# A change to a kernel

A Trainium2 kernel in raw Bass. Each change is traced through the code before it is run; then its result is given, and at the end why.

## The inputs

From the reference program:

~~~python
kernel_name = 'mk_macaron_d2_jaxref_r8_0cad33'
~~~

The reference program's inputs, by name, type and shape:

~~~text
L0_attn_x: float32 [4, 256, 512]
L0_attn_wq: float32 [512, 512]
L0_attn_wk: float32 [512, 128]
L0_attn_wv: float32 [512, 128]
L0_attn_wo: float32 [512, 512]
L0_ffn_gate_w: float32 [8, 512]
L0_ffn_base_w: float32 [512, 512]
L0_ffn_base_b: float32 [512]
L0_ffn_lora_A: float32 [8, 16, 512]
L0_ffn_lora_B: float32 [8, 512, 16]
L1_attn_in_proj_w: float32 [18560, 512]
L1_attn_conv_w: float32 [10240, 1, 4]
L1_attn_conv_b: float32 [10240]
L1_attn_dt_bias: float32 [128]
L1_attn_D: float32 [128]
L1_attn_norm_w: float32 [8192]
L1_attn_out_proj_w: float32 [512, 8192]
L1_ffn_W_gate: float32 [1376, 512]
L1_ffn_W_up: float32 [1376, 512]
L1_ffn_W_down: float32 [512, 1376]
~~~

## The kernel

This version passes the check below. Parts that the changes do not touch are left out, as marked.

~~~python
from contextlib import ExitStack
import numpy as np
import concourse.bass as bass
from concourse import mybir
ALU = mybir.AluOpType
ACT = mybir.ActivationFunctionType
F32 = mybir.dt.float32
F32R = mybir.dt.float32r
BF16 = mybir.dt.bfloat16
AX = mybir.AxisListType
P = 128
B, S, D = 4, 256, 512
# ... lines 13 to 21 left out
NF = -(-F // P)
MH, MP, NG, NST = 128, 64, 8, 128
INTER = MH * MP
TPG = INTER // NG // P
# ... lines 26 to 35 left out
def build(nc, x_in, w0_in, b0_in, lb_in, wqkv_in, wo_in, fa_in, fb_in, ma_in, mb_in, dtw_in, chp_in, cst_in, out):
# ... lines 37 to 128 left out
    gt = place("gt", [P, 2, NT * P], F32)
# ... lines 130 to 143 left out
    sq = place("sq", [P, NT * P], F32)
    sqt = place("sqt", [P, 512], F32)
# ... lines 146 to 196 left out
    m_y, m_yx, m_yg, m_yhi, m_ylo, m_sq, m_ss, m_out, m_osum = (
        sem(n) for n in ("m_y", "m_y_skip", "m_y_gated", "m_y_hi", "m_y_lo", "m_sq", "m_sumsq", "m_out_product",
                         "m_out_summed"))
    m_sqt = sem("m_square")
# ... lines 201 to 212 left out
    B0G = 2 * NF
    B0F = B0G + NG * TPG
# ... lines 215 to 218 left out
    FREE = 2
# ... lines 220 to 246 left out
    def conv_acc(g, c):
        n = conv_index(g, c)
        if n == 0 or n == 1:
            return sq[:, 512 * n:512 * n + 512]
        if n == 2:
            return sqt[:, :]
        if n == 3 or n == 4:
            return gt[:, 1, 512 * (n - 3):512 * (n - 3) + 512]
# ... lines 255 to 270 left out
    def _(sp):
# ... lines 272 to 294 left out
        def load_B(n, src, g=0, per=0):
# ... lines 296 to 298 left out
            elif m >= B0G or per:
                sp.wait_ge(m_out, g * (NT * per // 2) + OB + NT * ((m - B0G) // 2 + 1))
# ... lines 301 to 314 left out
        def mamba_B(i, g):
            src = mb_in[g * TPG + i] if isinstance(g, int) else mb_in[bass.ds(g * TPG + i, 1)].squeeze(0)
            load_B(B0G + i, src, g, TPG)
# ... lines 318 to 369 left out
    def _(pool):
# ... lines 371 to 385 left out
        nc.gpsimd.tensor_scalar(bh[:, :], bh[:, :], 0.5, None, ALU.mult).then_inc(const_b, 1)
        pool.wait_ge(const_b, 1)
        def bias(i, k):
            for t in range(NT + AHEAD - 3):
# ... lines 390 to 398 left out
                if i == 1 and 1 <= t <= 4:
                    lo_A(t - 1)
                if i == 1 and t == 5:
                    lo_B(0)
        bias(0, 0)
        nc.gpsimd.memset(kBD[0][:, :, :, :, :].bitcast(F32), 0.0).then_inc(pads, 1)
        def key_lo(b, j):
            rows = slice(32 * j, 32 * j + 32)
            kk = kBD[b % 2]
            pool.wait_ge(a_kh, 4 * b + j + 1)
            if b or j:
                pool.wait_ge(a_kl, 4 * b + j)
            if b:
                pool.wait_ge(a_p, 16 * (b - 1) + j + 4)
            else:
                pool.wait_ge(pads, 2)
            nc.gpsimd.tensor_tensor(kk[rows, 1, :, j, :], kT[rows, :, b * S:(b + 1) * S],
                                    kk[rows, 0, :, j, :].bitcast(F32), ALU.subtract).then_inc(a_kl, 1)
        layer_rstd(1, 4)
        layer_rstd(1, 5)
        for t in range(NT):
            pool.wait_ge(a_qh, t + 1)
            nc.gpsimd.tensor_tensor(qk[:, t % 2, 0:NH, HD:2 * HD].bitcast(F32R), qs[:, t % 2, :, :],
                                    qk[:, t % 2, 0:NH, 0:HD], ALU.subtract).then_inc(a_ql, 1)
            if AHEAD + 2 <= t + 3 < NT:
                layer_rstd(1, t + 3)
            if t >= 4:
                pool.wait_ge(a_ql, t + 1)
                key_lo(0, t - 4)
                pool.wait_ge(a_kl, t - 3)
        pool.wait_ge(a_proj, NT)
        nc.gpsimd.memset(kBD[1][:, :, :, :, :].bitcast(F32), 0.0).then_inc(pads, 1)
        for n in range(16 * B):
            b, s = n // 16, n % 16
            nk = 1 + s // 8
            pool.wait_ge(a_rc, n + 1)
            if s == 0:
                pool.wait_ge(a_kl, 4)
            elif b + 1 < B and 4 <= s < 8:
                pool.wait_ge(a_kl, 4 * (b + 1) + s - 3)
            sl = probs(n)[:, 0:nk, :, :].rearrange("p c j k -> p j c k")
            r = rc[:, n % RS, :].unsqueeze(2).unsqueeze(3).to_broadcast([P, 4, nk, P])
            nc.gpsimd.tensor_tensor(sl, sl, r, ALU.mult).then_inc(a_p, 1)
            if b + 1 < B and 3 <= s < 7:
                key_lo(b + 1, s - 3)
        def lo_A(n, g=0, per=0):
            pool.wait_ge(A_hi, g * per + n + 1)
            slot = n % SLOTA
            nc.gpsimd.tensor_tensor(wAl[:, slot, :], rawA[:, slot, :], wAh[:, slot, :].bitcast(F32),
                                    ALU.subtract).then_inc(A_lo, 1)
        def lo_B(n, g=0, per=0):
            pool.wait_ge(B_hi, g * per + n + 1)
            slot = n % SLOTB
            nc.gpsimd.tensor_tensor(wBl[:, slot, :], rawB[:, slot, :], wBh[:, slot, :].bitcast(F32),
                                    ALU.subtract).then_inc(B_lo, 1)
        for t in range(3):
            layer_rstd(2, t)
        bias(1, 2)
        def swiglu(i, k, a0, b0):
            steps = ln_steps(i, k)
            layer_rstd(k, AHEAD)
            layer_rstd(k, AHEAD + 1)
            for s in range(2 * NF):
                if s + 2 < 2 * NF or i == 0:
                    lo_A(a0 + 2 * (s + 2))
                    lo_A(a0 + 2 * (s + 2) + 1)
                if s + 1 < 2 * NF:
                    lo_B(b0 + s + 1)
                if s == NF and i == 0:
                    layer_rstd(k + 1, 0)
                    layer_rstd(k + 1, 1)
                if s in steps:
                    kn, t = steps[s]
                    if t % 4 < 2:
                        layer_rstd(kn, t + 2)
        swiglu(0, 3, 0, 0)
        lo_A(A0M + 4)
        lo_A(A0M + 5)
        for t in range(AHEAD, NT):
            layer_rstd(4, t)
# ... lines 479 to 495 stand in the diff
            nc.gpsimd.tensor_tensor(rstd[:, :], ss[:, :], cst[:, C_POW:C_POW + NT],
                                    ALU.pow).then_inc(m_rstd, 1)
        def step(v, g, last=False, first=False):
            for i in step_tiles(v, last):
                lo_A(A0G + i, g, NA_G)
            if v % 2 == 1:
                lo_B(B0G + v + 1, g, TPG)
                lo_B(B0G + v + 2, g, TPG)
            if v == 0 and not first:
                rstd_of(g - 1)
            square(v, g, 0)
            square(v, g, 1)
        def last_rstd(p):
            pool.wait_ge(m_var, NG + p + FREE)
            tiles = slice(4 * p, 4 * p + 4)
            nc.gpsimd.tensor_tensor(rstd[:, tiles], ss[:, tiles], cst[:, C_POW:C_POW + 4],
                                    ALU.pow).then_inc(m_rstd, 1)
        def finish():
            for u in range(4):
                lo_A(A0F + u)
            lo_B(B0F)
            square(TPG - 1, NG - 1, 0)
            last_rstd(0)
            square(TPG - 1, NG - 1, 1)
            for t in range(AHEAD):
                layer_rstd(5, t)
            last_rstd(1)
        lo_A(A0G + 5)
        pool.sem_inc(m_sq, FREE)
        pool.sem_inc(m_var, FREE)
        pool.sem_inc(m_rstd, FREE)
        step(0, 0, first=True)
        step(1, 0)
        for g in range(NG - 1):
            for v in range(2, TPG):
                step(v, g)
            step(0, g + 1)
            step(1, g + 1)
        for v in range(2, TPG - 1):
            step(v, NG - 1, last=True)
        finish()
        swiglu(1, 5, A0F, B0F)
    @block.scalar
    def _(act):
        def layer_hi(k, t, bank):
            act.wait_ge(ln_tp, 8 * k + t + 1)
            nc.scalar.activation(xTh[:, :, t * P:(t + 1) * P], ps[:, bank, :].rearrange("p (k t) -> p k t", k=KC),
                                 ACT.Copy).then_inc(ln_hi, 1)
        def normalise(k, t):
            a, n = t % 2, 8 * k + t
            act.wait_ge(ln_shift, SHIFTS[k] + t + 1)
            if n >= 2:
                act.wait_ge(ln_tp, n - 1)
            nc.scalar.activation(work[:, a, :], x[:, t, :], ACT.Identity, bias=bsh[:, a:a + 1],
                                 scale=brs[:, a:a + 1]).then_inc(ln_norm, 1)
        def w0_split(kc):
            act.wait_ge(w0_s[kc], 16)
            nc.scalar.activation(w0h[:, kc, :], w0raw[:, kc, :], ACT.Copy).then_inc(w0_hi, 1)
        def attention_constants():
            nc.scalar.activation(identb[:, :], ident, ACT.Copy).then_inc(act_step, 1)
            for j in range(4):
                nc.scalar.activation(negb[:, j, :], cst[:, C_NEG:C_NEG + P], ACT.Copy).then_inc(act_step, 1)
        w0_split(0)
        normalise(0, 0)
        w0_split(1)
        layer_hi(0, 0, 1)
        w0_split(2)
        w0_split(3)
        normalise(0, 1)
        act.wait_ge(lb_s, 16)
        nc.scalar.activation(lbh[:, :], lb_raw[:, :], ACT.Copy).then_inc(wres_hi, 1)
        def hi_A(n, g=0, per=0):
            act.wait_ge(rawA_s[n % SLOTA], g * (16 * per // SLOTA) + after_slot_fill(n, SLOTA))
            nc.scalar.activation(wAh[:, n % SLOTA, :], rawA[:, n % SLOTA, :], ACT.Copy).then_inc(A_hi, 1)
        def hi_B(n, g=0, per=0):
            act.wait_ge(rawB_s[n % SLOTB], g * (16 * per // SLOTB) + after_slot_fill(n, SLOTB))
            nc.scalar.activation(wBh[:, n % SLOTB, :], rawB[:, n % SLOTB, :], ACT.Copy).then_inc(B_hi, 1)
        def experts(i, k):
            if i == 1:
                normalise(k, 0)
                normalise(k, 1)
                layer_hi(k, 0, 1)
            for t in range(NT + AHEAD - 1):
                layer_hi(*ln_tile(k, t + 1), 1)
                if t + 2 < NT + AHEAD:
                    normalise(*ln_tile(k, t + 2))
                if 0 <= t - 1 < NT:
                    n = 8 * i + t - 1
                    act.wait_ge(l0_lwt, n + 1)
                    if n >= 2:
                        act.wait_ge(l0_lora, n - 1)
                    nc.scalar.activation(lwTh[:, n % 2, :], ps[:, 0, 0:P], ACT.Copy).then_inc(l0_lwhi, 1)
                if 0 <= t < NT:
                    act.wait_ge(l0_max, 8 * i + t + 1)
                    nc.scalar.activation(e2[:, t % 2, :], v8[:, t % 2, 0:1], ACT.Exp, bias=v8[:, t % 2, 1:2],
                                         scale=-1.0).then_inc(l0_exp, 1)
                if i == 0 and t == 1:
                    attention_constants()
                if i == 0 and t == 2:
                    act.wait_ge(wq_s, 16)
                    nc.scalar.activation(wqh[:, :, :], wqraw[:, :, :], ACT.Copy).then_inc(wres_hi, 1)
                if i == 0 and t == 4:
                    act.wait_ge(wo_s, 16)
                    nc.scalar.activation(woh[:, :, :], worh[:, :, :], ACT.Copy).then_inc(wres_hi, 1)
                if i == 1 and 1 <= t <= 4:
                    hi_A(t - 1)
                if i == 1 and t == 5:
# ... lines 603 to 676 left out
                if s + 1 < 2 * NF:
                    hi_B(b0 + s + 1)
                act.wait_ge(f_gu, 2 * n + 1)
                if n >= 2:
                    act.wait_ge(f_h, n - 1)
                nc.scalar.activation(gs[:, n % 2, :], ps[:, 2 * (n % 2), :], ACT.Silu).then_inc(f_g, 1)
                if s in steps:
                    layer_hi(*steps[s], 2 - 2 * (n % 2))
                act.wait_ge(f_h, n + 1)
                if s >= 2:
                    act.wait_ge(m_out, DN[i] + s - 1)
                nc.scalar.activation(hh[:, n % 2, :], hs[:, n % 2, :], ACT.Copy).then_inc(f_hh, 1)
        act.wait_ge(l0_lora, 2 * NT)
        act.wait_ge(chp_s, 16)
        swiglu(0, 3, 0, 0)
        def fetch_params(slot, g):
            if isinstance(g, int):
                px, pbc = chp[:, g * TPG * PX:(g + 1) * TPG * PX], chp[:, CP_BC + g * 2 * PBC:CP_BC + (g + 1) * 2 * PBC]
            else:
                px = chp[:, bass.ds(g * (TPG * PX), TPG * PX)]
                pbc = chp[:, bass.ds(g * (2 * PBC) + CP_BC, 2 * PBC)]
            nc.scalar.activation(gpar[:, slot, 0:TPG * PX], px, ACT.Copy).then_inc(m_par, 1)
            nc.scalar.activation(gpar[:, slot, TPG * PX:], pbc, ACT.Copy).then_inc(m_par, 1)
        def fetch_starts(to, g, n):
            heads = slice(2 * TPG * g, 2 * TPG * g + n) if isinstance(g, int) else bass.ds(g * (2 * TPG), n)
            nc.scalar.activation(to[:, :, :], ctok[:, :, heads], ACT.Copy).then_inc(m_par, 1)
        def param(slot, tile, which):
            at = TPG * PX + tile * PBC + which if tile < 2 else (tile - 2) // 2 * PX + which
            return gpar[:, slot, at:at + 1]
        def conv_start(g, c, slot):
            n = conv_index(g, c)
            act.wait_ge(m_in, chunk_count(g, c))
            if n >= 6:
                act.wait_ge(m_conv, n - 1)
            elif n == 5:
                act.wait_ge(ln_tp, 40)
            nc.scalar.activation(conv_acc(g, c), ps[:, chunk_bank(g, c), :], ACT.Identity,
                                 bias=param(slot, c // 2, 4),
                                 scale=param(slot, c // 2, 3)).then_inc(m_acc, 1)
        def conv_silu(g, c):
            tile, half = c // 2, slice(512 * (c % 2), 512 * (c % 2) + 512)
            act.wait_ge(m_tap, 3 * conv_index(g, c) + 3)
            if tile < 2:
                dst = (bT, cT)[tile][:, half]
                if not (isinstance(g, int) and g == 0):
                    act.wait_ge(m_cb, g * B)
            else:
                v = (tile - 2) // 2
                dst = xc[:, v % 2, half]
                if not (isinstance(g, int) and g * TPG + v < 2):
                    act.wait_ge(m_yg, 2 * (g * TPG + v - 1) + FREE)
            nc.scalar.activation(dst, conv_acc(g, c), ACT.Silu).then_inc(m_conv, 1)
        def gate_silu(g, c):
            v = (c // 2 - 2) // 2
            act.wait_ge(m_in, chunk_count(g, c))
            if not (isinstance(g, int) and g * TPG + v < 2):
                act.wait_ge(m_ylo, 2 * (g * TPG + v - 1) + FREE)
                act.wait_ge(m_sq, 2 * (g * TPG + v - 1) + FREE)
            nc.scalar.activation(gt[:, v % 2, 512 * (c % 2):512 * (c % 2) + 512], ps[:, chunk_bank(g, c), :],
                                 ACT.Silu).then_inc(m_gate, 1)
        def spans(v, g, p):
            k = g * TPG + v
            if k == 0:
                act.wait_ge(m_first[p], 48)
            else:
                act.wait_ge(m_rows[v % 2], 16 * (k // 2 + v % 2))
            for h in range(2):
                for t in range(4 * p, 4 * p + 4):
                    start = ctok[:, t, h:h + 1] if k == 0 else gc1[:, t, h:h + 1] if v == 0 else gc0[:, t, 2 * v + h:2 * v + h + 1]
                    last = nc.scalar.activation(eb[:, v % 2, h, t, :], eb[:, v % 2, h, t, :], ACT.Relu, bias=start,
                                                scale=-1.0)
            last.then_inc(m_neg, 1)
        def decay_exp(v, g, p):
            act.wait_ge(m_neg, 2 * (g * TPG + v) + p + 1)
            e = eb[:, v % 2, :, 4 * p:4 * p + 4, :].rearrange("p h t q -> p h (t q)")
            nc.scalar.activation(e, e, ACT.Exp, scale=-1.0).then_inc(m_exp, 1)
        def y_hi(g, v, p):
            k = g * TPG + v
            act.wait_ge(m_yg, 2 * k + p + 1 + FREE)
            act.wait_ge(m_out, g * (NT * TPG // 2) + OB + NT * (v // 2) - 4 + 4 * p)
# ... lines 757 to 762 stand in the diff
            gate = [c for c in todo if c not in conv]
            slot = 0
            tiles = step_tiles(v, last)
            if v == 0:
                act.wait_ge(m_yhi, 2 * g * TPG + FREE)
            for i in tiles[:len(tiles) // 2]:
                hi_A(A0G + i, g, NA_G)
            if v == 0:
                fetch_params(0, g)
                fetch_starts(gc0, g, 2 * TPG)
                act.wait_ge(m_par, 6 * (g + 1) + 3)
            elif v == TPG - 1:
                slot = 1
                fetch_params(1, g + 1)
                fetch_starts(gc1, g + 1, 2)
                act.wait_ge(m_par, 6 * (g + 1) + 6)
            vn = next_step(v, g)
            conv_start(gn, conv[0], slot)
            spans(*vn, 0)
            conv_start(gn, conv[1], slot)
            for i in tiles[len(tiles) // 2:]:
                hi_A(A0G + i, g, NA_G)
            if len(conv) > 2:
                conv_silu(gn, conv[0])
                conv_start(gn, conv[2], slot)
# ... lines 788 to 794 stand in the diff
                conv_start(gn, conv[5], slot)
                spans(*vn, 1)
                conv_silu(gn, conv[4])
                conv_silu(gn, conv[5])
            else:
                spans(*vn, 1)
# ... lines 801 to 809 stand in the diff
            if v % 2 == 1:
                hi_B(B0G + v + 1, g, TPG)
                hi_B(B0G + v + 2, g, TPG)
        def finish():
            for u in range(4):
# ... lines 815 to 821 stand in the diff
                layer_hi(5, t - 1, YBANK[(t - 1) % 2])
            layer_hi(5, AHEAD - 1, YBANK[(AHEAD - 1) % 2])
        def dt_act(p, i):
            cols = slice(512 * p, 512 * p + 512)
            if i == 0:
                act.wait_ge(m_dtp, p + 1)
                nc.scalar.activation(dts[:, 0, cols], ps[:, (3, 6)[p], :], ACT.Identity,
                                     bias=chp[:, CP_DT:CP_DT + 1]).then_inc(m_dts, 1)
                return
            act.wait_ge(m_dts, 4 * p + i)
            if i == 1:
                nc.scalar.activation(dts[:, 1, cols], dts[:, 0, cols], ACT.Abs).then_inc(m_dts, 1)
            elif i == 2:
                nc.scalar.activation(dts[:, 2, cols], dts[:, 1, cols], ACT.Exp, scale=-1.0).then_inc(m_dts, 1)
            else:
                nc.scalar.activation(dts[:, 1, cols], dts[:, 2, cols], ACT.Ln, bias=1.0).then_inc(m_dts, 1)
        def dt_tokens(p):
            act.wait_ge(m_dtt, p + 1)
            nc.scalar.activation(dtt[:, 4 * p:4 * p + 4, :], ps[:, (7, 6)[p], :].rearrange("p (t h) -> p t h", t=4),
                                 ACT.Copy).then_inc(m_dttok, 1)
        def running_sums(p):
            act.wait_ge(m_cst, p + 1)
            nc.scalar.activation(csf[:, 4 * p:4 * p + 4, :], ps[:, 4, :].rearrange("p (t l) -> p t l", t=4),
                                 ACT.Copy).then_inc(m_csf, 1)
        def token_sums(p):
            act.wait_ge(m_ctt, p + 1)
            nc.scalar.activation(ctok[:, 4 * p:4 * p + 4, :], ps[:, 7, :].rearrange("p (t h) -> p t h", t=4),
                                 ACT.Copy).then_inc(m_ctok, 1)
        def end_decay(p):
            act.wait_ge(m_end, p + 1)
            nc.scalar.activation(wdt[:, 2 * p:2 * p + 2, :],
                                 ps[:, YBANK[p], 0:2 * P].rearrange("p (b h) -> p b h", b=2), ACT.Exp).then_inc(m_u, 1)
        def first_exp(p):
            e = eb[:, 0, :, NT + 2 * p:NT + 2 * p + 2, :].rearrange("p h t q -> p h (t q)")
            nc.scalar.activation(e, e, ACT.Exp)
            decay_exp(0, 0, p)
        fetch_params(1, 0)
        act.wait_ge(m_par, 2)
        conv_start(0, 0, 1)
        hi_A(A0M + 4)
        hi_A(A0M + 5)
        layer_hi(4, 4, 4)
        dt_act(0, 0)
        dt_act(0, 1)
        layer_hi(4, 5, 5)
        dt_act(0, 2)
        conv_start(0, 2, 1)
        layer_hi(4, 6, 4)
        layer_hi(4, 7, 5)
        dt_act(0, 3)
        conv_start(0, 4, 1)
        hi_B(B0G)
        hi_B(B0G + 1)
        dt_tokens(0)
        dt_act(1, 0)
        dt_act(1, 1)
        dt_act(1, 2)
        running_sums(0)
        dt_act(1, 3)
        conv_start(0, 1, 1)
        conv_start(0, 3, 1)
        dt_tokens(1)
        token_sums(0)
        conv_silu(0, 0)
        conv_silu(0, 2)
        conv_start(0, 5, 1)
        running_sums(1)
        conv_silu(0, 4)
        conv_silu(0, 1)
        conv_silu(0, 3)
        gate_silu(0, 6)
        token_sums(1)
        spans(0, 0, 0)
        conv_silu(0, 5)
        gate_silu(0, 7)
        hi_A(A0G + 5)
        end_decay(0)
        end_decay(1)
        first_exp(0)
        spans(0, 0, 1)
# ... lines 902 to 918 left out
    def _(dve):
# ... lines 920 to 933 left out
        def layer_norm(k, t):
# ... lines 935 to 938 left out
            nc.vector.tensor_scalar(work[:, s, :], x[:, t, :], bmv[:, s, 0:1], brs[:, s:s + 1],
                                    ALU.subtract, ALU.mult).then_inc(ln_norm, 1)
        def shift(k, t):
# ... lines 942 to 945 left out
            nc.vector.tensor_scalar(bsh[:, a:a + 1], bmv[:, a, 0:1], brs[:, a:a + 1], -1.0, ALU.mult,
                                    ALU.mult).then_inc(ln_shift, 1)
# ... lines 948 to 962 left out
        def experts(i, k):
# ... lines 964 to 988 left out
            for t in range(NT + AHEAD - 1):
# ... lines 990 to 994 left out
                if 0 <= t - 2 < NT:
# ... lines 996 to 998 left out
                    nc.vector.scalar_tensor_tensor(out=x[:, m, 0:HALF0], in0=ps[:, 2 + m % 3, 0:HALF0], scalar=0.5,
                                                   in1=x[:, m, 0:HALF0], op0=ALU.mult, op1=ALU.add)
                    nc.vector.scalar_tensor_tensor(out=x[:, m, HALF0:D], in0=ps[:, 5 + m % 3, 0:D - HALF0], scalar=0.5,
                                                   in1=x[:, m, HALF0:D], op0=ALU.mult,
# ... lines 1003 to 1008 left out
                if 0 <= t < NT:
# ... lines 1010 to 1019 left out
                    nc.vector.tensor_scalar(dn[:, s, 0:1], e2[:, s, :], 1.0, 0.5, ALU.add, ALU.mult)
                    link(nc.vector.tensor_scalar(oh[:, s, 1, :], iota, i8f[:, s, 1:2], e2[:, s, :],
                                                 ALU.is_equal, ALU.mult))
# ... lines 1023 to 1026 left out
                    nc.vector.scalar_tensor_tensor(
# ... lines 1028 to 1030 left out
                        op0=ALU.mult, op1=ALU.mult).then_inc(l0_lw, 1)
        dve.wait_ge(cst_in_s, 16)
        experts(0, 0)
        def rope(t):
# ... lines 1035 to 1042 left out
            for m, (h0, nh) in enumerate(((0, 24), (24, 16))):
# ... lines 1044 to 1047 left out
                nc.vector.tensor_tensor(t1, src, cos.unsqueeze(1).to_broadcast([P, nh, HD]), ALU.mult)
                for o in range(2):
                    last = nc.vector.tensor_tensor(
                        rs[:, h0:h0 + nh, 8 * o:8 * o + 8], src[:, :, 8 - 8 * o:16 - 8 * o],
                        sin[:, 8 * o:8 * o + 8].unsqueeze(1).to_broadcast([P, nh, 8]), ALU.mult)
# ... lines 1053 to 1059 left out
        def attention():
# ... lines 1061 to 1079 left out
            for n in range(N + LAG + 4):
                if n < N:
# ... lines 1082 to 1089 left out
                    nc.vector.tensor_scalar(nm[:, n % 2, :], mx[:, n % 2, :], -HD ** -0.5, None,
                                            ALU.mult).then_inc(a_nm, 1)
# ... lines 1092 to 1116 left out
        def swiglu(i, k):
# ... lines 1118 to 1123 left out
            for s in range(2 * NF):
# ... lines 1125 to 1132 left out
                nc.vector.tensor_tensor(hs[:, n % 2, :], ps[:, 2 * (n % 2) + 1, :], gs[:, n % 2, :],
                                        ALU.mult).then_inc(f_h, 1)
# ... lines 1135 to 1149 left out
                if s % NF == NF - 1 and (i, s) != (0, 2 * NF - 1):
                    dve.wait_ge(m_out, DN[i] + s + 1)
                    for q in range(4):
                        t = 4 * (s // NF) + q
                        nc.vector.scalar_tensor_tensor(out=x[:, t, :], in0=ps[:, 4 + q, :], scalar=0.5, in1=x[:, t, :],
                                                       op0=ALU.mult, op1=ALU.add).then_inc(x_new, 1)
# ... lines 1156 to 1166 left out
        def taps(g, c, which=(1, 2, 3)):
# ... lines 1168 to 1170 left out
            for j in which:
# ... lines 1172 to 1175 left out
                nc.vector.scalar_tensor_tensor(out=acc[:, :, j:S], in0=src[:, :, 0:S - j],
                                               scalar=param(g, c // 2, 3 - j), in1=acc[:, :, j:S],
                                               op0=ALU.mult, op1=ALU.add).then_inc(m_tap, 1)
        def mask_cb(g, b):
# ... lines 1180 to 1182 left out
            nc.vector.tensor_tensor(cbD[:, 2 * b:2 * b + 2, :], same, tri.unsqueeze(1).to_broadcast([P, 2, P]), ALU.mult)
            nc.vector.tensor_copy(cbO[:, b, :], ps[:, bank, P:2 * P]).then_inc(m_cbm, 1)
        def scale_x(v, g, p):
# ... lines 1186 to 1189 left out
            nc.vector.tensor_tensor(xdt[:, 4 * p:4 * p + 4, :].rearrange("p t (h d) -> p t h d", h=2), src,
                                    dtt[:, 4 * p:4 * p + 4, h].unsqueeze(3).to_broadcast([P, 4, 2, MP]), ALU.mult)
            nc.vector.tensor_tensor(xo[:, 2 * p:2 * p + 2, :].rearrange("p t (h d) -> p t h d", h=2), src[:, 0:4:2],
                                    wdt[:, 2 * p:2 * p + 2, h].unsqueeze(3).to_broadcast([P, 2, 2, MP]),
                                    ALU.mult).then_inc(m_xdt, 1)
        def decay_off(v, g, p):
# ... lines 1196 to 1205 left out
            nc.vector.tensor_tensor(e, e, w.unsqueeze(1).to_broadcast([P, 2, 2 * P]), ALU.mult)
        def decay(v, g, p):
# ... lines 1208 to 1210 left out
            nc.vector.tensor_tensor(e, e, w.unsqueeze(1).to_broadcast([P, 2, 4 * P]), ALU.mult).then_inc(m_s, 1)
        def skip(g, v, p):
            k = 2 * (g * TPG + v) + p
            half = slice(512 * p, 512 * p + 512)
            dve.wait_ge(m_y, k + 1 + FREE)
            nc.vector.scalar_tensor_tensor(out=xc[:, v % 2, half], in0=xc[:, v % 2, half],
                                           scalar=param(g, 2 + 2 * v, 5), in1=ps[:, YBANK[p], :], op0=ALU.mult,
                                           op1=ALU.add).then_inc(m_yx, 1)
        def gate(g, v, p):
            k = 2 * (g * TPG + v) + p
            half = slice(512 * p, 512 * p + 512)
            dve.wait_ge(m_yx, k + 1 + FREE)
            dve.wait_ge(m_gate, k + 1)
            nc.vector.tensor_tensor(gt[:, v % 2, half], xc[:, v % 2, half], gt[:, v % 2, half],
                                    ALU.mult).then_inc(m_yg, 1)
        def y_lo(g, v, p):
            half = slice(512 * p, 512 * p + 512)
            dve.wait_ge(m_yhi, 2 * (g * TPG + v) + p + 1 + FREE)
            nc.vector.scalar_tensor_tensor(out=yTl[:, v % 2, half], in0=gt[:, v % 2, half],
                                           scalar=param(g, 2 + 2 * v, 6), in1=yTh[:, v % 2, half].bitcast(F32),
                                           op0=ALU.mult, op1=ALU.subtract).then_inc(m_ylo, 1)
        def update(g, t):
# ... lines 1233 to 1235 left out
            nc.vector.scalar_tensor_tensor(out=x[:, t, :], in0=oacc[:, t, :], scalar=rstd[:, t:t + 1],
                                           in1=x[:, t, :], op0=ALU.mult, op1=ALU.add).then_inc(x_new, 1)
# ... lines 1238 to 1250 left out
        def mean_square(g, bank):
            dve.wait_ge(m_ss, g + 1 + FREE)
            nc.vector.tensor_scalar(ss[:, :], ps[:, bank, 0:NT], 1.0 / GROUP, EPS, ALU.mult,
                                    ALU.add).then_inc(m_var, 1)
        def last_mean_square(p):
            dve.wait_ge(m_ss, NG + p + FREE)
            nc.vector.tensor_scalar(ss[:, 4 * p:4 * p + 4], ps[:, SBANK[p], 0:4], 1.0 / GROUP, EPS, ALU.mult,
# ... lines 1258 to 1337 left out
        def add_down(t):
            nc.vector.scalar_tensor_tensor(out=x[:, t, :], in0=ps[:, t, :], scalar=0.5, in1=x[:, t, :],
                                           op0=ALU.mult, op1=ALU.add).then_inc(x_new, 1)
# ... lines 1341 to 1347 left out
        def decay_rate(p):
            dve.wait_ge(m_dttok, p + 1)
            rows = slice(4 * p, 4 * p + 4)
            nc.vector.tensor_tensor(dA[:, rows, :], dtt[:, rows, :],
                                    cst[:, C_A:C_A + MH].unsqueeze(1).to_broadcast([P, 4, MH]),
                                    ALU.mult).then_inc(m_dA, 1)
        def end_weights(p):
            dve.wait_ge(m_u, p + 1)
            nc.vector.tensor_tensor(wdt[:, 2 * p:2 * p + 2, :], wdt[:, 2 * p:2 * p + 2, :],
                                    dtt[:, 4 * p:4 * p + 4:2, :], ALU.mult).then_inc(m_wdt, 1)
# ... lines 1358 to 1387 left out
        dve.sem_inc(m_yg, FREE)
# ... lines 1389 to 1413 left out
    def _(pe):
# ... lines 1415 to 1432 left out
        def experts(i, k):
# ... lines 1434 to 1449 left out
            for t in range(-1, NT + AHEAD - 1):
# ... lines 1451 to 1453 left out
                if 0 <= t < NT:
# ... lines 1455 to 1462 left out
                    for n, (a, w, kc) in enumerate(passes):
# ... lines 1464 to 1475 left out
                        for half in range(2):
                            last = mm(ps[:, (2, 5)[half] + t % 3, 0:HALF0], a[kc],
                                      w[:, kc, half * HALF0:(half + 1) * HALF0], n == 0, n == len(passes) - 1)
# ... lines 1479 to 1583 left out
        def swiglu(i, k, a0, b0):
# ... lines 1585 to 1590 left out
            for s in range(2 * NF + 1):
                n = 2 * NF * i + s
                if s < 2 * NF:
                    half = s // NF
                    if s % NF == 0:
                        pe.wait_ge(ln_lo, 8 * k + 4 + 4 * half)
# ... lines 1597 to 1601 left out
                    for u in range(2):
# ... lines 1603 to 1605 left out
                        cols = slice(512 * half, 512 * half + 512)
# ... lines 1607 to 1628 left out
        def in_chunk(g, c):
            tile, half = c // 2, c % 2
# ... lines 1631 to 1654 left out
            cols = slice(512 * half, 512 * half + 512)
# ... lines 1656 to 1698 left out
        def out_products(v, g, half):
            k, j = g * TPG + v, v // 2
            nb = [(B0G + v - 1) % SLOTB, (B0G + v) % SLOTB]
            if half == 0:
                pe.wait_ge(B_lo, B0G + g * TPG + v + 1)
            pe.wait_ge(m_ylo, 2 * k + half + 1 + FREE)
            for t in range(4 * half, 4 * half + 4):
# ... lines 1706 to 1720 left out
        def sum_squares(g, bank):
            pe.wait_ge(m_sq, 2 * TPG * (g + 1) + FREE)
            pe.wait_ge(m_osum, 32 * g + 24 + 6 + FREE)
            for t in range(NT):
                last = mm(ps[:, bank, t:t + 1], sq[:, t * P:(t + 1) * P], ones, True, True)
# ... lines 1726 to 1749 left out
        def last_out(t, vs):
            cols = slice(t * P, (t + 1) * P)
            nb = [(B0G + v) % SLOTB for v in vs]
            return product(ps[:, FBANK[t], :], [yTh[:, v % 2, cols] for v in vs], [yTl[:, v % 2, cols] for v in vs],
                           [wBh[:, q, :] for q in nb], [wBl[:, q, :] for q in nb], vs[0] == TPG - 2, vs[-1] == TPG - 1)
        def last_squares(p):
            pe.wait_ge(m_sq, 2 * TPG * NG - 1 + p + FREE)
# ... lines 1757 to 1760 left out
            for t in range(4):
                last = mm(ps[:, SBANK[p], t:t + 1], sq[:, (4 * p + t) * P:(4 * p + t + 1) * P], ones, True, True)
            last.then_inc(m_ss, 1)
        def finish():
            g, v = NG - 1, TPG - 1
            k, osum = g * TPG + v, 32 * (NG - 1) + 24 + FREE
            pe.wait_ge(B_lo, B0G + k)
# ... lines 1768 to 1779 left out
            pe.wait_ge(B_lo, B0G + k + 1)
# ... lines 1781 to 1943 left out
~~~

## The check

Each version is built for the chip and then run in the instruction-level simulator with its race detector on. The run must end, and the outputs must be finite and agree with the reference within bounds. A version can fail by a data race, a semaphore race, a deadlock, NaN or inf, wrong values, a read of memory that it has not written, or a refusal by the build. The simulator fills memory that was never written with NaN and refuses most reads of bytes that still belong to an earlier tile.

## Change 1, to the kernel above

~~~diff
--- before.py
+++ after.py
@@ -479,17 +479,13 @@
         lo_B(B0G)
         lo_B(B0G + 1)
         def square(v, g, p):
-            pool.wait_ge(m_yg, 2 * (g * TPG + v) + p + 1 + FREE)
             half = slice(512 * p, 512 * p + 512)
-            y = gt[:, v % 2, half]
+            pool.wait_ge(m_sqt, 2 * (g * TPG + v) + p + 1)
             if v == 0:
                 pool.wait_ge(m_ss, g + FREE)
-                nc.gpsimd.tensor_tensor(sq[:, half], y, y, ALU.mult).then_inc(m_sq, 1)
+                nc.gpsimd.tensor_copy(sq[:, half], sqt[:, :]).then_inc(m_sq, 1)
             else:
-                k = g * 2 * (TPG - 1) + 2 * (v - 1) + p + 1
                 pool.wait_ge(m_sq, 2 * (g * TPG + v) + p + FREE)
-                nc.gpsimd.tensor_tensor(sqt[:, :], y, y, ALU.mult).then_inc(m_sqt, 1)
-                pool.wait_ge(m_sqt, k)
                 nc.gpsimd.tensor_tensor(sq[:, half], sq[:, half], sqt[:, :], ALU.add).then_inc(m_sq, 1)
         def rstd_of(g):
             pool.wait_ge(m_var, g + 1 + FREE)
@@ -757,6 +753,11 @@
             half = slice(512 * p, 512 * p + 512)
             nc.scalar.activation(yTh[:, v % 2, half], gt[:, v % 2, half], ACT.Copy,
                                  scale=param(0, 2 + 2 * v, 6)).then_inc(m_yhi, 1)
+        def y_square(g, v, p):
+            k = 2 * (g * TPG + v) + p
+            act.wait_ge(m_yg, k + 1 + FREE)
+            act.wait_ge(m_sq, k + FREE)
+            nc.scalar.activation(sqt[:, :], gt[:, v % 2, 512 * p:512 * p + 512], ACT.Square).then_inc(m_sqt, 1)
         def step(v, g, last=False, first=False):
             gn, todo = step_chunks(v, g, last)
             conv = [c for c in todo if c < 4 or (c // 2) % 2 == 0]
@@ -788,7 +789,9 @@
                 conv_silu(gn, conv[1])
                 conv_start(gn, conv[3], slot)
                 y_hi(g, v, 0)
+                y_square(g, v, 0)
                 y_hi(g, v, 1)
+                y_square(g, v, 1)
                 conv_silu(gn, conv[2])
                 conv_start(gn, conv[4], slot)
                 conv_silu(gn, conv[3])
@@ -801,9 +804,11 @@
                 conv_silu(gn, conv[0])
                 conv_silu(gn, conv[1])
                 y_hi(g, v, 0)
+                y_square(g, v, 0)
             gate_silu(gn, gate[0])
             if len(conv) == 2:
                 y_hi(g, v, 1)
+                y_square(g, v, 1)
             gate_silu(gn, gate[1])
             decay_exp(*vn, 0)
             decay_exp(*vn, 1)
@@ -815,7 +820,9 @@
                 hi_A(A0F + u)
             hi_B(B0F)
             y_hi(NG - 1, TPG - 1, 0)
+            y_square(NG - 1, TPG - 1, 0)
             y_hi(NG - 1, TPG - 1, 1)
+            y_square(NG - 1, TPG - 1, 1)
             normalise(5, 0)
             for t in range(1, AHEAD):
                 normalise(5, t)
~~~

### Trace

1. The hunks in order.
   - Pool `square`: the wait on `m_yg` and the read of `gt` go. A wait `m_sqt >= 2*(g*TPG+v)+p+1` comes in. At v = 0 it copies `sqt` to `sq[:, half]`; otherwise it adds `sqt` into `sq`. Pool no longer writes `sqt` or increments `m_sqt`.
   - ACT gains `y_square(g, v, p)`: waits on `m_yg` and `m_sq`, reads a half of `gt`, writes `sqt`, increments `m_sqt`.
   - ACT `step`, branch with many convolutions: `y_square` after each of the two `y_hi`.
   - ACT `step`, other branch: `y_square(g, v, 0)` after `y_hi(g, v, 0)`, and `y_square(g, v, 1)` after `y_hi(g, v, 1)`, between the two `gate_silu`.
   - ACT `finish`: `y_square` for p = 0 and 1 of the last tile.

2. Legality. `sqt` is `[P, 512]` F32 in SBUF, and `gt[:, v % 2, 512*p:512*p+512]` is 512 columns of F32. `ACT.Square` is listed among the activation functions. The Pool `tensor_copy` is SBUF to SBUF, with no PSUM operand. Shapes agree: `sq[:, half]` is 512 columns. Nothing new is allocated.

3. Counts of `m_sqt`. Each `y_square` adds 1, with k = 2*(g*TPG+v)+p, so after item k the value is k+1. `square` waits for exactly 2*(g*TPG+v)+p+1. With TPG = 8192 // 8 // 128 = 8, the last item is g = 7, v = 7, p = 1: k = 127, wait 128. The first is k = 0, wait 1. The old count skipped v = 0; the new one includes it, and both sides agree.

4. Is `sqt` overwritten while Pool still reads it? `act.wait_ge(m_sq, k + FREE)` asks for k Pool squares beyond the initial FREE = 2. Item k = 1 needs 3, which `square(0, 0, 0)` supplies after reading `sqt`. The single buffer is therefore handed back and forth strictly. The price is that ACT cannot pass `y_square(g, v, 1)` until Pool has finished `square(g, v, 0)`.

5. `sqt` is also `conv_acc` for n = 2. In the setup, ACT starts chunks 0, 2, 4, so chunk 4 of group 0 is presumably that one. Its last read is `conv_silu(0, 4)`, which writes an `xc` half that `skip` reads later, and `gate` waits on `m_yx` before raising `m_yg`. `y_square(0, 0, 0)` waits for `m_yg >= 3`. The taps precede `conv_silu` by `m_tap`. The chain from `conv_silu` to the scan passes through left-out lines, but the old accumulator is consumed before the value that `m_yg` announces can exist. No clash is shown.

6. Is `gt` overwritten before `y_square` reads it? `gate_silu` waits for `m_sq >= 2*(g*TPG+v-1)+FREE`. The Pool square behind that count waited on `m_sqt`, which is raised at completion of `y_square`. The slot is protected through Pool.

7. The question from step 4: does Pool ever need something that ACT issues after `y_square(g, v, 1)`, before it can run `square(g, v, 0)`? Pool `step`, in order:
   - `for i in step_tiles(v, last): lo_A(A0G + i, g, NA_G)`
   - `if v % 2 == 1: lo_B(B0G + v + 1, g, TPG)` and `lo_B(B0G + v + 2, g, TPG)`
   - for v = 0, `rstd_of(g - 1)` unless first
   - `square(v, g, 0)`, `square(v, g, 1)`

   The `lo_A` waits need `A_hi`. ACT issues both halves of `hi_A` over `tiles` before any `y_hi`, so that part closes.

8. The `lo_B` waits. `lo_B(n, g, per)` does `pool.wait_ge(B_hi, g * per + n + 1)`. For g = 0, v = 1 the first is n = B0G+2, so it needs `B_hi >= B0G+3`. On ACT, `hi_B` raises `B_hi` once per fill. Before the steps, ACT has called `hi_B(B0G)` and `hi_B(B0G + 1)`, which makes B0G+2 fills in all, counting fills 0 to B0G-1 from the first swiglu. The next fill, `hi_B(B0G + v + 1, g, TPG)`, stands under `if v % 2 == 1:` at the end of ACT `step`, after both `gate_silu` and both `decay_exp`.

9. Running the start by hand. FREE puts `m_sq` at 2.
   - Step (0, 0): ACT `y_square(0,0,0)` has k = 0 and waits for `m_sq >= 2`; it passes. Pool copies, `m_sq` = 3. `y_square(0,0,1)` has k = 1 and waits for 3; it passes. Pool copies, `m_sq` = 4. v = 0 is even and the call has `first=True`, so Pool has neither `lo_B` nor `rstd_of` in front.
   - Step (1, 0): Pool does its `lo_A`, then stands at `lo_B(B0G+2)` waiting for `B_hi >= B0G+3`, while `B_hi` is B0G+2.
   - ACT: `y_square(0,1,0)` has k = 2, waits for `m_sq >= 4` and can pass. `m_sqt` becomes 3. `y_square(0,1,1)` has k = 3 and waits for `m_sq >= 5`.
   - The fifth count comes only from `square(1, 0, 0)`, which stands behind Pool's `lo_B`. The `B_hi` increment that `lo_B` needs stands behind ACT's `y_square(0,1,1)`.

10. Can either engine step past its wait? Pool and ACT each take their instructions in program order; the Trainium skill's PSUM page gives the ScalarE and GpSimdE queues as strict FIFO. The waits are explicit on each stream. Whichever `len(conv)` branch is taken, `y_square(g, v, 1)` precedes `if v % 2 == 1: hi_B(...)`, so the branch does not matter.

11. Could the left-out ACT lines (902 to 918) supply fill B0G+2 earlier? Pool's own fills run B0G, B0G+1, then v+1 and v+2 for odd v, up to `lo_B(B0F)` with B0F = B0G+64. ACT's printed calls cover the same sequence once: 2, then two per odd v, then `hi_B(B0F)` in `finish`. An extra fill there would break the one-to-one count. Other producers of `m_sq` also fail: the printed `pool.sem_inc(m_sq, FREE)` is the only seed, and it is already counted.

12. Why the earlier form did not lock: Pool's squares waited on `m_yg` from DVE, and ACT did not wait for the current tile's square. `gate_silu` waits on counts of the tile before its own. The new wait joins ACT's step v to Pool's step v, while Pool's step v already depended on the end of ACT's step v.

13. Remaining places. At v = 0 of g = 1 Pool has `rstd_of(0)` before the square, which adds a dependence on `m_var`; it is reached only after the stop in step 9. In `finish`, ACT issues `hi_A` and `hi_B(B0F)` before the squares, so that place has no such cycle.

14. Weighing. Counts, operands and buffer handover hold. The cycle in step 9 is certain on every schedule: ACT waits for `m_sq >= 5` in front of `hi_B(B0G+2)`, and Pool waits for `B_hi >= B0G+3` in front of `square(1, 0, 0)`. It is met in the second tile of group 0, before any output from the scan is complete. The forecast is a deadlock.

Verdict before the run: it deadlocks (chance of passing: 3 in 100).

### Result

The version deadlocked.

~~~text
DeadlockException: Deadlock detected!
simulate(): machine quiescent with 32 timeline(s) still parked — deadlock:
  core 0 I-10088: parked on SemWait { wait: SyncWait { sync_type: semaphore, id: 205, ant_name: Some("m_exp"), wait_mode: sem_ge_imm, wait_value: Some(5), wait_reg: None }, receive_overhead_ns: 7 }
  core 0 I-1543: parked on SemWait { wait: SyncWait { sync_type: semaphore, id: 176, ant_name: Some("wB_hi"), wait_mode: sem_ge_imm, wait_value: Some(25), wait_reg: None }, receive_overhead_ns: 35 }
[cut]
~~~

## Trying a fix

Step 9 found it: `B_hi` wait 25 is B0G+3, Pool's `lo_B`, behind which the fifth `m_sq` count stands; the `m_exp` wait of 5 is downstream. The message is cut. Both `y_square` calls must follow `hi_B`, which leaves Pool's order alone.

~~~diff
--- before.py
+++ after.py
@@ -790,7 +790,5 @@
                 conv_start(gn, conv[3], slot)
                 y_hi(g, v, 0)
-                y_square(g, v, 0)
                 y_hi(g, v, 1)
-                y_square(g, v, 1)
                 conv_silu(gn, conv[2])
                 conv_start(gn, conv[4], slot)
@@ -805,9 +803,7 @@
                 conv_silu(gn, conv[1])
                 y_hi(g, v, 0)
-                y_square(g, v, 0)
             gate_silu(gn, gate[0])
             if len(conv) == 2:
                 y_hi(g, v, 1)
-                y_square(g, v, 1)
             gate_silu(gn, gate[1])
             decay_exp(*vn, 0)
@@ -816,4 +812,6 @@
                 hi_B(B0G + v + 1, g, TPG)
                 hi_B(B0G + v + 2, g, TPG)
+            y_square(g, v, 0)
+            y_square(g, v, 1)
         def finish():
             for u in range(4):
~~~

Every `hi_A` and `hi_B` that Pool's step needs is now issued before ACT waits for that step's square. The gates of the step likely write the other `gt` slot, so the later read stays safe. The remaining risk is v = 0: `square` there waits on `m_ss` and `rstd_of(g - 1)`, and left-out PE or DVE lines may need ACT's next step first. The counts are unchanged. Chance of passing: 77 in 100.

The patched version passed the check.

The run confirms that the moved calls end the deadlock; the patched version was not run on a chip. The patch cures the fault and keeps the square on ACT. "Both `y_square` calls must follow `hi_B`" is too strong: `y_square(0, 1, 0)` needs `m_sq` at 4, already reached, and a step of even v issues no `hi_B`. What is given up is the earlier place of the calls that need not have moved. The `gt` slot was a guess at left-out lines. That nothing at v = 0 needs ACT's next step first also rests on left-out lines; the pass bears it out.

## Why change 1 failed

The rule: on two in-order engines, no wait may stand in front of the work that the other engine needs before it can satisfy that wait. It comes from the waits in the code plus the strict FIFO that the Trainium skill's PSUM page gives the ScalarE and GpSimdE queues. Before the change Pool computed the square itself, and ACT had no wait on the current tile's square. On that reading a chip would be expected to hang too, but that was not run.

The trace in hindsight. The forecast was right, and by the real cause: step 9 decided it. Step 12 is false in "`gate_silu` waits on counts of the tile before its own": for tile K the wait is 2*(K-1)+2, which covers squares only through tile K-2, two before. Its "Pool's step v already depended on the end of ACT's step v" holds only for odd v, since the `hi_B` and `lo_B` calls stand under `if v % 2 == 1:`. Step 5 ("presumably") rests on the left-out `conv_index` and tap lines. Step 11 infers the content of left-out ACT lines; the parked `wB_hi` wait settles that no earlier fill met it. Step 13 closes `finish` without the left-out load and PE lines; the patched version leaves `finish` as it was and passes, which bears the step out. Step 14 is false in "before any output from the scan is complete": the `y_square` calls of step 9 pass `act.wait_ge(m_yg, k + 1 + FREE)`, so tile 0's gated output already exists when the cycle closes.

To carry over. When work moves from one in-order engine to another and the second engine gains a wait on the first, list what stands before the releasing instruction on the first engine, and check that none of it needs, directly or through a third engine, something the second engine issues after its new wait.
